# A change to a kernel

A Trainium2 kernel in raw Bass. Each change is traced through the code before it is run; then its result is given, and at the end why.

## The kernel

This version passes the check below. Parts that the changes do not touch are left out, as marked.

~~~python
from contextlib import ExitStack
import numpy as np
import concourse.bass as bass
from concourse import mybir
F32 = mybir.dt.float32
F32R = mybir.dt.float32r
ALU = mybir.AluOpType
ACT = mybir.ActivationFunctionType
AX = mybir.AxisListType
P = 128
SEQS, TOK, DIM = 8, 128, 256
KC = DIM // P
ALL = SEQS * TOK
HALF = ALL // 2
EPS = 1e-5
HEADS, DK, SLOTS = 16, 128, 64
PAIRS = HEADS // 2
GROUPS = SEQS // 2
CLAMP = 32.0
S_RANK = 16
QUAD = 32
C_TRI, C_TRIS, C_ID, C_COS, C_SIN, C_ONE, C_FREQ, C_BEFORE, C_LOW_W, C_LOW_U = 0, 128, 256, 384, 512, 640, 641, 645, 709, 710
C_ALL = C_LOW_U + 1
def constants():
    c = np.zeros((P, C_ALL), np.float32)
    j, t = np.arange(P)[:, None], np.arange(TOK)[None, :]
    c[:, C_TRI:C_TRI + TOK] = j <= t
    c[:, C_TRIS:C_TRIS + TOK] = (j <= t) * np.float32(DK ** -0.5)
    c[:, C_ID:C_ID + P] = np.eye(P)
    freq = (1.0 / 10000.0 ** (np.arange(0, DK, 2, dtype=np.float32) / np.float32(DK))).astype(np.float32)
    angle = (np.arange(TOK, dtype=np.float32)[None, :] * freq[:, None]).astype(np.float32)
    cos, sin = np.cos(angle.astype(np.float64)), np.sin(angle.astype(np.float64))
    c[:, C_COS:C_COS + TOK] = np.concatenate([cos, cos])
    c[:, C_SIN:C_SIN + TOK] = np.concatenate([sin, -sin])
    c[[S_RANK, QUAD + S_RANK], C_ONE] = 1.0
    c[:, C_FREQ:C_FREQ + 4] = [1.0, 10000.0 ** -0.5, 1.0, 10000.0 ** -0.5]
    c[QUAD:2 * QUAD, C_LOW_W] = c[3 * QUAD:, C_LOW_W] = -1.0
    c[2 * QUAD:, C_LOW_U] = -1.0
    e = np.arange(8)
    c[:, C_BEFORE:C_BEFORE + 64] = (e[None, :] < e[:, None]).astype(np.float32).reshape(1, 64)
    return c
FILLS = [("QK", 0), ("ST", 0), ("QK", 1), ("SN", 0), ("QK", 2), ("VG", 0), ("VG", 1), ("QK", 3), ("QK", 4),
    ("SN", 1), ("VG", 2), ("QK", 5), ("QK", 6), ("VG", 3), ("ST", 1), ("VG", 4), ("VG", 5), ("QK", 7), ("VG", 6),
    ("VG", 7), ("CS", 0), ("CS", 1)]
NFILL = len(FILLS)
NDRAIN = NFILL - 2
PLACE = {f: n for n, f in enumerate(FILLS)}
SPREAD = 14
LEAD = 4
def at(i, g):
    return 4 * i + g + 1 + LEAD
def fill_bank(place, attend):
    return place % 8 if place < SPREAD and not attend else place % 2
def last_use(place):
    same = [p for p in range(place) if fill_bank(p, False) == fill_bank(place, False)]
    return max(same, default=None)
def filled(r, f):
    return NFILL * r + PLACE[f] + 1
def drained(r, f):
    return NDRAIN * r + PLACE[f] + 1
PE_ORDER = [("A", 0), ("E", 0), ("A", 1), ("QK", 0), ("ST", 0), ("E", 1), ("T", 0), ("A", 2), ("W", 0), ("QK", 1),
# ... lines 62 to 65 left out
DVE_ORDER = [("A", 0), ("E", 0), ("A", 1), ("SUM", 0), ("QK", 0), ("E", 1), ("W", 0), ("A", 2), ("ST", 0), ("QK", 1),
# ... lines 67 to 69 left out
    ("MS", 3), ("VG", 4), ("VG", 5), ("Y", 1), ("O", 3), ("OT", 2), ("QK", 7), ("OT", 3), ("VG", 6), ("Y", 2),
    ("VG", 7), ("Y", 3)]
ACT_ORDER = [("W2P", 0), ("E", 0), ("T", 0), ("VGHI", 0), ("E", 1), ("O", 0), ("E", 2), ("T", 1), ("VG", 0),
    ("SN", 0), ("VG", 1), ("WOHI", 0), ("T", 2), ("E", 3), ("ST", 0), ("O", 1), ("T", 3), ("OT", 0), ("O", 2),
    ("VG", 2), ("SN", 1), ("VG", 3), ("OT", 1), ("O", 3), ("VG", 4), ("VG", 5), ("OT", 2), ("VG", 6), ("OT", 3),
    ("QKHI", 0), ("ST", 1), ("VG", 7), ("CS", 0), ("CS", 1)]
POOL_ORDER = [("E", 0), ("WO", 0), ("QK", 0), ("VGLO", 0), ("E", 1), ("QK", 1), ("MS", 0), ("E", 2), ("QK", 2),
    ("E", 3), ("WOLO", 0), ("QK", 3), ("SN", 0), ("MS", 1), ("QK", 4), ("MS", 2), ("QK", 5), ("QK", 6), ("MS", 3),
    ("QK", 7), ("SN", 1), ("QKLO", 0)]
PE_LAST = [("A", 0), ("A", 1), ("E", 0), ("A", 2), ("E", 1), ("T", 0), ("A", 3), ("W", 0), ("E", 2), ("T", 1),
    ("O", 0), ("W", 1), ("E", 3), ("O", 1), ("T", 2), ("W", 2), ("T", 3), ("OT", 0), ("O", 2), ("W", 3), ("OT", 1),
    ("Y", 0), ("O", 3), ("Y", 1), ("OT", 2), ("Y", 2), ("OT", 3), ("Y", 3)]
DVE_LAST = [("A", 0), ("A", 1), ("E", 0), ("A", 2), ("SUM", 0), ("E", 1), ("A", 3), ("W", 0), ("SUM", 1), ("E", 2),
    ("W", 1), ("MS", 0), ("E", 3), ("SUM", 2), ("O", 0), ("MS", 1), ("W", 2), ("SUM", 3), ("O", 1), ("OT", 0),
    ("MS", 2), ("W", 3), ("OT", 1), ("Y", 0), ("O", 2), ("N2", 0), ("MS", 3), ("Y", 1), ("OT", 2), ("O", 3),
    ("N2", 1), ("Y", 2), ("OT", 3), ("N2", 2), ("Y", 3), ("N2", 3)]
ACT_LAST = [("WOHI", 0), ("E", 0), ("T", 0), ("E", 1), ("T", 1), ("O", 0), ("E", 2), ("T", 2), ("E", 3), ("O", 1),
    ("T", 3), ("OT", 0), ("O", 2), ("OT", 1), ("O", 3), ("OT", 2), ("OT", 3)]
POOL_LAST = [("WO", 0), ("WOLO", 0), ("E", 0), ("E", 1), ("E", 2), ("MS", 0), ("E", 3), ("MS", 1), ("MS", 2),
    ("MS", 3), ("N2", 0), ("N2", 1), ("N2", 2), ("N2", 3)]
DVE_FIRST = [("QK", 0), ("ST", 0), ("QK", 1), ("SN", 0), ("QK", 2), ("VG", 0), ("VG", 1), ("QK", 3), ("QK", 4),
    ("SN", 1), ("VG", 2), ("QK", 5), ("QK", 6), ("VG", 3), ("ST", 1), ("VG", 4), ("VG", 5), ("QK", 7), ("VG", 6),
    ("VG", 7)]
ACT_FIRST = [("W2P", 0), ("ST", 0), ("VG", 0), ("VG", 1), ("SN", 0), ("VG", 2), ("SN", 1), ("VG", 3), ("VG", 4),
    ("ST", 1), ("VG", 5), ("QKHI", 0), ("VG", 6), ("VG", 7), ("CS", 0), ("CS", 1)]
POOL_FIRST = [("QK", 0), ("QK", 1), ("QK", 2), ("SN", 0), ("QK", 3), ("QK", 4), ("SN", 1), ("QK", 5), ("QK", 6),
    ("QKLO", 0), ("QK", 7)]
PROJECTING = {"QK", "VG", "ST", "SN", "CS", "W2P", "VGHI", "VGLO", "QKHI", "QKLO"}
def turns(orders, i, attend, project, split_qk, split_vg):
    usual, first, last = orders
    order = first if not attend else usual if project else last
    for step, n in order:
        if step in ("QKHI", "QKLO") and not split_qk or step in ("VGHI", "VGLO") and not split_vg:
            continue
        if (project if step in PROJECTING else attend):
            yield step, n
def every_turn(engine, run, before_loop=lambda: None):
    run(-1, attend=False, project=True, split_qk=True, split_vg=False)
    before_loop()
    with engine.Fori(0, PAIRS - 2) as i:
        run(i, attend=True, project=True, split_qk=True, split_vg=True)
    run(PAIRS - 2, attend=True, project=True, split_qk=False, split_vg=True)
    run(PAIRS - 1, attend=True, project=False, split_qk=False, split_vg=False)
def split_product(pe, out, w_hi, w_lo, m_hi, m_lo, first=True, last=True):
    pe.matmul(out, w_hi, m_hi, start=first, stop=False)
    pe.matmul(out, w_hi, m_lo, start=False, stop=False)
    return pe.matmul(out, w_lo, m_hi, start=False, stop=last)
def bank(ps, a, b, k):
    return ps[:, a:b].rearrange("p (k c) -> p k c", k=k)
class Norm:
    def __init__(self, nc, ctx, banks, xs, hn, ht_hi, ht_lo, ident, name):
        sb = lambda n, s: ctx.enter_context(nc.sbuf_tensor(f"{name}_{n}", s, F32))
        sem = lambda n: ctx.enter_context(nc.semaphore(f"{name}_{n}"))
        self.banks, self.xs, self.hn, self.ht_hi, self.ht_lo, self.ident = banks, xs, hn, ht_hi, ht_lo, ident
        self.stats, self.mv = sb("stats", [P, SEQS, 6]), sb("mv", [P, SEQS, 2])
        self.var_eps, self.rstd, self.minus_half = sb("var_eps", [P, SEQS, 1]), sb("rstd", [P, SEQS, 1]), sb("minus_half", [P, SEQS])
        self.stats_done, self.mv_done, self.var_done = sem("stats_done"), sem("mv_done"), sem("var_done")
        self.half_set, self.rstd_done, self.hn_done = sem("half_set"), sem("rstd_done"), sem("hn_done")
        self.turned, self.hi_done, self.lo_done = sem("turned"), sem("hi_done"), sem("lo_done")
    def vector_stats(self, dve, x_in):
        for half in range(2):
            seqs = slice(4 * half, 4 * half + 4)
            dve.wait_ge(x_in[half], 16)
            for b in range(4 * half, 4 * half + 4):
                dve.bn_stats(out=self.stats[:, b, :], in_=self.xs[:, b, :]).then_inc(self.stats_done, 1)
            for b in range(4 * half, 4 * half + 4):
                dve.wait_ge(self.stats_done, b + 1)
                dve.bn_aggr(out=self.mv[:, b, :], in_=self.stats[:, b, :]).then_inc(self.mv_done, 1)
            dve.wait_ge(self.mv_done, 4 * half + 4)
            dve.tensor_scalar(self.var_eps[:, seqs, 0], self.mv[:, seqs, 1], EPS, None, ALU.add).then_inc(self.var_done, 1)
    def vector_norm(self, dve, half):
        dve.wait_ge(self.rstd_done, half + 1)
        for b in range(4 * half, 4 * half + 4):
            dve.tensor_scalar(self.hn[:, b, :], self.xs[:, b, :], self.mv[:, b, 0:1], self.rstd[:, b, 0:1],
                              ALU.subtract, ALU.mult).then_inc(self.hn_done, 1)
    def pool(self, pool):
        pool.memset(self.minus_half[:, :], -0.5).then_inc(self.half_set, 1)
        pool.wait_ge(self.half_set, 1)
        for half in range(2):
            seqs = slice(4 * half, 4 * half + 4)
            pool.wait_ge(self.var_done, half + 1)
            pool.tensor_tensor(self.rstd[:, seqs, 0], self.var_eps[:, seqs, 0], self.minus_half[:, seqs], ALU.pow).then_inc(self.rstd_done, 1)
    def tensor(self, pe, normalised_here=True):
        for half in range(2):
            if normalised_here:
                pe.wait_ge(self.hn_done, 4 * half + 4)
            for kc in range(KC):
                for b in range(4):
                    mm = pe.transpose(self.banks[2 * half + kc][:, b * TOK:(b + 1) * TOK],
                                      self.hn[:, 4 * half + b, kc * P:(kc + 1) * P], self.ident)
                mm.then_inc(self.turned, 1)
    def scalar(self, act):
        for n in range(4):
            half, kc = n // 2, n % 2
            act.wait_ge(self.turned, n + 1)
            act.activation(self.ht_hi[:, kc, half * HALF:(half + 1) * HALF], self.banks[n][:, :], ACT.Copy).then_inc(self.hi_done, 1)
    def vector_low(self, dve, steps=range(4)):
        for n in steps:
            half, kc = n // 2, n % 2
            cols = slice(half * HALF, (half + 1) * HALF)
            dve.wait_ge(self.hi_done, n + 1)
            dve.tensor_tensor(self.ht_lo[:, kc, cols], self.banks[n][:, :], self.ht_hi[:, kc, cols].bitcast(F32),
                              ALU.subtract).then_inc(self.lo_done, 1)
TWO_PI = 2 * np.pi
TWO_PI_HI = 6.28125
ROUNDER = 1.5 * 2 ** 23
class Rotary:
    def __init__(self, nc, ctx, con):
        sb = lambda n, s: ctx.enter_context(nc.sbuf_tensor(f"rotary_{n}", s, F32))
        sem = lambda n: ctx.enter_context(nc.semaphore(f"rotary_{n}"))
        self.con, self.pos = con, sb("pos", [P, SEQS, 2])
        self.angle, self.turns, self.trig = sb("angle", [P, 2, SEQS, 4]), sb("turns", [P, 2, SEQS, 4]), sb("trig", [P, 2, SEQS, 4])
        self.cos, self.sin = sb("cos", [P, SEQS, 4, 2]), sb("sin", [P, SEQS, 4, 2])
        self.pos_in, self.table, self.trig_done, self.tables_done = sem("pos_in"), sem("table"), sem("trig_done"), sem("tables_done")
    def vector_angles(self, dve):
# ... lines 185 to 187 left out
        for c in range(SEQS):
            dve.tensor_tensor(angle[:, 0, c, :].rearrange("p (a f) -> p a f", a=2), pos[:, c, :].unsqueeze(2).to_broadcast([P, 2, 2]),
                              freq, ALU.mult).then_inc(table, 1)
        n = SEQS
        dve.wait_ge(table, n)
        dve.tensor_scalar(angle[:, 1, :, :], angle[:, 0, :, :], np.pi / 2, None, ALU.add).then_inc(table, 1)
        dve.wait_ge(table, n + 1)
        dve.tensor_scalar(turns_[:, :, :, :], angle[:, :, :, :], 1 / TWO_PI, ROUNDER, ALU.mult, ALU.add).then_inc(table, 1)
        dve.wait_ge(table, n + 2)
        dve.tensor_scalar(turns_[:, :, :, :], turns_[:, :, :, :], ROUNDER, None, ALU.subtract).then_inc(table, 1)
        dve.wait_ge(table, n + 3)
        dve.scalar_tensor_tensor(out=angle[:, :, :, :], in0=turns_[:, :, :, :], scalar=-TWO_PI_HI, in1=angle[:, :, :, :],
                                 op0=ALU.mult, op1=ALU.add).then_inc(table, 1)
        dve.wait_ge(table, n + 4)
        dve.scalar_tensor_tensor(out=angle[:, :, :, :], in0=turns_[:, :, :, :], scalar=-(TWO_PI - TWO_PI_HI), in1=angle[:, :, :, :],
                                 op0=ALU.mult, op1=ALU.add).then_inc(table, 1)
        dve.wait_ge(table, n + 5)
        dve.tensor_scalar(angle[:, :, :, :], angle[:, :, :, :], -3.1415925, 3.1415925, ALU.max, ALU.min).then_inc(table, 1)
    def scalar(self, act):
        act.wait_ge(self.table, SEQS + 6)
        act.activation(self.trig[:, :, :, :], self.angle[:, :, :, :], ACT.Sin).then_inc(self.trig_done, 1)
    def vector_tables(self, dve):
        cos, sin, trig = self.cos, self.sin, self.trig
        dve.wait_ge(self.trig_done, 1)
        for c in range(2):
            dve.tensor_copy(cos[:, :, :, c], trig[:, 1, :, :]).then_inc(self.tables_done, 1)
            dve.tensor_scalar(sin[:, :, :, c], trig[:, 0, :, :], 2.0 * c - 1.0, None, ALU.mult).then_inc(self.tables_done, 1)
        dve.wait_ge(self.tables_done, 4)
def slot_attention(nc, banks, xs, hn, ht_hi, ht_lo, con, rotary, early, x_in, a):
    tri, tris = con[:, C_TRI:C_TRI + TOK], con[:, C_TRIS:C_TRIS + TOK]
    ident, cos, sin = con[:, C_ID:C_ID + P], con[:, C_COS:C_COS + TOK], con[:, C_SIN:C_SIN + TOK]
    with ExitStack() as ctx:
        def sb(name, shape, dt=F32):
            return ctx.enter_context(nc.sbuf_tensor("sa_" + name, shape, dt))
        def sem(name):
            return ctx.enter_context(nc.semaphore("sa_" + name))
        qk_raw, vg_raw = sb("qk_raw", [P, KC, 512]), sb("vg_raw", [P, KC, 512])
        qk_hi, qk_lo = sb("qk_hi", [P, KC, 512], F32R), sb("qk_lo", [P, KC, 512], F32R)
        vg_hi, vg_lo = sb("vg_hi", [P, KC, 512], F32R), sb("vg_lo", [P, KC, 512], F32R)
        wo_raw, wo = sb("wo_raw", [P, 2, DIM]), sb("wo", [P, 2, DIM])
        wo_hi, wo_lo = sb("wo_hi", [P, 2, DIM], F32R), sb("wo_lo", [P, 2, DIM], F32R)
        gnorm, half_gnorm = sb("gnorm", [P, 1]), sb("half_gnorm", [P, 1])
        ws1_raw, ws1_hi, ws1_lo = sb("ws1_raw", [P, KC, P]), sb("ws1_hi", [P, KC, P], F32R), sb("ws1_lo", [P, KC, P], F32R)
        ws2_raw, ws2, ws2_pair = sb("ws2_raw", [P, PAIRS, P]), sb("ws2", [P, PAIRS, P], F32R), sb("ws2_pair", [P, P], F32R)
        us = sb("us", [P, ALL], F32R)
        rope_cos, rope_sin = sb("rope_cos", [P, 2, HALF]), sb("rope_sin", [P, 2, HALF])
        qt, kt = sb("qt", [P, 2, ALL]), sb("kt", [P, 2, ALL])
        v, gate, th = sb("v", [P, SEQS, 2 * DK]), sb("gate", [P, SEQS, 2 * DK]), sb("th", [P, 2, 2 * DK])
        u_full = gate[:, 0:4, :].rearrange("p b c -> p (b c)")
        st, sn = sb("st", [P, 2, HALF]), sb("sn", [P, 2, HALF])
        es, es_t = sb("es", [P, SEQS, 2 * SLOTS]), sb("es_t", [P, 2, ALL])
        es_hi, es_lo, tri_r = sb("es_hi", [P, 2, HALF], F32R), sb("es_lo", [P, 2, HALF], F32R), sb("tri_r", [P, TOK], F32R)
# ... lines 240 to 251 left out
        qk_hi_done, qk_lo_done, vg_hi_done, vg_lo_done = sem("qk_hi_done"), sem("qk_lo_done"), sem("vg_hi_done"), sem("vg_lo_done")
        u_ready, u_full_done, us_done = sem("u_ready"), sem("u_full_done"), sem("us_done")
        es_hi_done, es_lo_done, tri_done = sem("es_hi_done"), sem("es_lo_done"), sem("tri_done")
        wo_hi_done, wo_lo_done, ogt_lo_done = sem("wo_hi_done"), sem("wo_lo_done"), sem("ogt_lo_done")
        wo_scaled, zeros_set, half_set, pair_done = sem("wo_scaled"), sem("zeros_set"), sem("half_set"), sem("pair_done")
        fill, drain, summed = sem("fill"), sem("drain"), sem("summed")
        rope_parts, roped, v_done, th_done = sem("rope_parts"), sem("roped"), sem("v_done"), sem("th_done")
        es_t_done, es_done, enz_done = sem("es_t_done"), sem("es_done"), sem("enz_done")
        a_ready, e_ready, t_ready, w_ready = sem("a_ready"), sem("e_ready"), sem("t_ready"), sem("w_ready")
        o_ready, ot_ready, y_ready = sem("o_ready"), sem("ot_ready"), sem("y_ready")
        masked, scaled, topped, shifted = sem("masked"), sem("scaled"), sem("topped"), sem("shifted")
        totalled, eps_done, w2_done, msq_done = sem("totalled"), sem("eps_done"), sem("w2_done"), sem("msq_done")
        og_done, added = sem("og_done"), sem("added")
# ... lines 265 to 271 left out
        def _(sp):
            sp.dma_start(xs[:, 0:4, :], a["x"][0:4].rearrange("b t d -> t b d")).then_inc(x_in[0], 16)
            sp.dma_start(con[:, :], a["constants"]).then_inc(con_in, 16)
            sp.dma_start(xs[:, 4:8, :], a["x"][4:8].rearrange("b t d -> t b d")).then_inc(x_in[1], 16)
            sp.dma_start(rotary.pos[:, :, :], a["pos"].rearrange("b t p -> t b p")).then_inc(rotary.pos_in, 16)
            sp.dma_start(ws1_raw[:, :, :], a["ws1"]).then_inc(ws1_in, 16)
            sp.dma_start(qk_raw[:, :, :], a["wqk"][0]).then_inc(qk_in, 16)
            sp.dma_start(ws2_raw[:, :, :], a["ws2"]).then_inc(ws2_in, 16)
            sp.dma_start(vg_raw[:, :, :], a["wvg"][0]).then_inc(vg_in, 16)
            sp.dma_start(gnorm[:, :], a["g_norm"]).then_inc(gnorm_in, 16)
            sp.dma_start(wo_raw[:, :, :], a["wo"][0]).then_inc(wo_in, 16)
            sp.wait_ge(qk_lo_done, 1)
            sp.dma_start(qk_raw[:, :, :], a["wqk"][1]).then_inc(qk_in, 16)
            sp.wait_ge(vg_lo_done, 1)
            sp.dma_start(vg_raw[:, :, :], a["wvg"][1]).then_inc(vg_in, 16)
            with sp.Fori(0, PAIRS - 2) as i:
                sp.wait_ge(vg_lo_done, i + 2)
                sp.dma_start(vg_raw[:, :, :], a["wvg"][i + 2]).then_inc(vg_in, 16)
                sp.wait_ge(wo_scaled, i + 2)
                sp.dma_start(wo_raw[:, :, :], a["wo"][i + 1]).then_inc(wo_in, 16)
                sp.wait_ge(qk_lo_done, i + 2)
                sp.dma_start(qk_raw[:, :, :], a["wqk"][i + 2]).then_inc(qk_in, 16)
            sp.wait_ge(wo_scaled, PAIRS)
            sp.dma_start(wo_raw[:, :, :], a["wo"][PAIRS - 1]).then_inc(wo_in, 16)
            sp.dma_start(early["wkv"][:, :], a["wkv"]).then_inc(early["par_in"], 16)
            sp.dma_start(early["ctx_all"][:, :, :], a["ctx_t"].rearrange("b c t -> c b t")).then_inc(early["ctx_in"], 16)
        @block.tensor
        def _(pe):
            for s in (a_ready, e_ready, t_ready, w_ready, o_ready, ot_ready, y_ready):
                pe.sem_inc(s, LEAD)
            pe.wait_ge(con_in, 16)
# ... lines 303 to 312 left out
            def run(i, attend, project, split_qk, split_vg):
                r = i + 1
                for step, n in turns((PE_ORDER, PE_ORDER, PE_LAST), i, attend, project, split_qk, split_vg):
                    g = n
                    if step in PROJECTING:
                        place = PLACE[step, n]
                        ps = banks[fill_bank(place, attend)]
                        if not attend:
                            if last_use(place) is not None:
                                pe.wait_ge(drain, last_use(place) + 1)
                        elif place >= 2:
                            pe.wait_ge(drain, NDRAIN * r + place - 1)
                        else:
                            pe.wait_ge(summed, 2 * r - 1 + place)
                    if step == "A":
                        if g % 2 == 0:
                            pe.wait_ge(roped, 8 * i + 4 * (g // 2) + 4)
                        pe.wait_ge(masked, at(i, g - 1))
                        for u in range(4):
                            b, h = 2 * g + u // 2, u % 2
                            mm = pe.matmul(ps_a[:, u * TOK:(u + 1) * TOK], kt[:, h, b * TOK:(b + 1) * TOK],
                                           qt[:, h, b * TOK:(b + 1) * TOK], start=True, stop=True)
                        mm.then_inc(a_ready, 1)
                    elif step == "E":
                        pe.wait_ge(masked, at(i, g))
# ... lines 338 to 363 left out
                    elif step == "O":
                        pe.wait_ge(w2_done, at(i, g))
                        pe.wait_ge(v_done, 8 * i + 2 * g + 2)
                        pe.wait_ge(og_done, at(i, g - 2))
                        for u in range(4):
# ... lines 369 to 432 left out
        def _(dve):
# ... lines 434 to 454 left out
            def run(i, attend, project, split_qk, split_vg):
                r = i + 1
                for step, n in turns((DVE_ORDER, DVE_FIRST, DVE_LAST), i, attend, project, split_qk, split_vg):
# ... lines 458 to 477 left out
                    elif step == "SUM":
# ... lines 479 to 482 left out
                        dve.scalar_tensor_tensor(out=eps_t2[:, g, :], in0=total[:, g, :], scalar=EPS, in1=total[:, g, :],
                                                 op0=ALU.mult, op1=ALU.mult).then_inc(eps_done, 1)
                    elif step == "W":
                        dve.wait_ge(w_ready, at(i, g))
                        dve.wait_ge(o_ready, at(i, g - 2))
                        dve.tensor_tensor(w2t[:, s, :, :], bank(ps_w, 0, 512, 4),
                                          tri.unsqueeze(1).to_broadcast([P, 4, TOK]), ALU.mult).then_inc(w2_done, 1)
                    elif step == "MS":
                        dve.wait_ge(squared, at(i, g))
                        dve.wait_ge(eps_done, at(i, g))
                        dve.wait_ge(rms_done, at(i, g - 2))
                        dve.scalar_tensor_tensor(out=msq[:, s, :], in0=ss[:, s, :], scalar=1.0 / DK, in1=eps_t2[:, g, :],
                                                 op0=ALU.mult, op1=ALU.add).then_inc(msq_done, 1)
                    elif step == "O":
                        dve.wait_ge(rms_done, at(i, g))
                        dve.wait_ge(drain, drained(i, ("VG", 2 * g + 1)))
                        dve.wait_ge(ot_ready, at(i, g - 2))
                        for u in range(4):
# ... lines 501 to 510 left out
                    elif step == "Y":
                        dve.wait_ge(y_ready, at(i, g))
                        dve.wait_ge(added, at(i, g - 1))
                        dve.tensor_tensor(xs[:, 2 * g:2 * g + 2, :], bank(ps_y, 0, 512, 2), xs[:, 2 * g:2 * g + 2, :],
                                          ALU.add).then_inc(added, 1)
                    elif step == "N2":
                        dve.wait_ge(added, at(i, g))
                        for b in range(2 * g, 2 * g + 2):
                            dve.bn_stats(out=stats2[:, b, :], in_=xs[:, b, :]).then_inc(stats2_done, 1)
                        for b in range(2 * g, 2 * g + 2):
                            dve.wait_ge(stats2_done, b + 1)
                            dve.bn_aggr(out=early["mv"][:, b, :], in_=stats2[:, b, :]).then_inc(mv2_done, 1)
                        dve.wait_ge(mv2_done, 2 * g + 2)
                        dve.tensor_scalar(var2[:, 2 * g:2 * g + 2], early["mv"][:, 2 * g:2 * g + 2, 1], EPS, None, ALU.add).then_inc(var2_done, 1)
                    elif step == "QK":
                        if attend or n >= 2:
                            dve.wait_ge(roped, 8 * r + n - 1)
                        cos4 = cos.unsqueeze(1).to_broadcast([P, 4, TOK])
                        sin4 = sin.unsqueeze(1).to_broadcast([P, 4, TOK])
                        psv = bank(ps, 0, 512, 4)
                        rs = rope_sin[:, s, :].rearrange("p (b t) -> p b t", b=4)
                        dve.tensor_tensor(rope_cos[:, s, :].rearrange("p (b t) -> p b t", b=4), psv, cos4, ALU.mult)
                        dve.tensor_tensor(rs[0:64], psv[64:128], sin4[64:128], ALU.mult)
                        dve.tensor_tensor(rs[64:128], psv[0:64], sin4[0:64], ALU.mult).then_inc(drain, 1)
                    elif step == "VG":
                        dve.wait_ge(th_done, 8 * r + n + 1)
                        if attend:
                            dve.wait_ge(og_done, at(i, n // 2))
                        dve.scalar_tensor_tensor(out=gate[:, n, :], in0=th[:, s, :], scalar=1.0, in1=ps[:, 256:512],
                                                 op0=ALU.add, op1=ALU.mult).then_inc(drain, 1)
                    elif step in ("ST", "SN"):
                        dst, done = (st, es_t_done) if step == "ST" else (sn, es_done)
                        if attend:
                            dve.wait_ge(done, 2 * r + n - 1)
                        dve.tensor_scalar(dst[:, n, :], ps[:, :], -CLAMP, CLAMP, ALU.max, ALU.min).then_inc(drain, 1)
            every_turn(dve, run, before_loop=lambda: (rotary.vector_angles(dve), rotary.vector_tables(dve)))
        @block.scalar
        def _(act):
# ... lines 549 to 563 left out
            def run(i, attend, project, split_qk, split_vg):
                r = i + 1
                for step, n in turns((ACT_ORDER, ACT_FIRST, ACT_LAST), i, attend, project, split_qk, split_vg):
# ... lines 567 to 572 left out
                    if step == "W2P":
                        if attend:
                            act.wait_ge(fill, filled(i, ("SN", 1)))
                        act.activation(ws2_pair[:, :], ws2[:, r, :].bitcast(F32), ACT.Copy).then_inc(pair_done, 1)
                    elif step == "VGHI":
# ... lines 578 to 649 left out
        def _(pool):
# ... lines 651 to 661 left out
            pool.wait_ge(gnorm_in, 16)
            pool.tensor_scalar(half_gnorm[:, :], gnorm[:, :], 0.5, None, ALU.mult).then_inc(half_set, 1)
            pool.wait_ge(half_set, 2)
            def run(i, attend, project, split_qk, split_vg):
                r = i + 1
                for step, n in turns((POOL_ORDER, POOL_FIRST, POOL_LAST), i, attend, project, split_qk, split_vg):
                    g, s = n, n % 2
                    if step == "QK":
                        c, h, dst = n // 4, n % 4 // 2, (qt, kt)[n % 2]
                        pool.wait_ge(drain, drained(r, ("QK", n)))
                        if attend:
                            pool.wait_ge(a_ready, at(i, 2 * c + 1))
                        pool.tensor_tensor(dst[:, h, c * HALF:(c + 1) * HALF], rope_cos[:, s, :], rope_sin[:, s, :],
                                           ALU.add).then_inc(roped, 1)
                    elif step == "E":
                        pool.wait_ge(exp_done, at(i, g))
                        pool.wait_ge(enz_done, 2 * i + g // 2 + 1)
                        pool.wait_ge(t_ready, at(i, g - 2))
                        pool.tensor_tensor(qe[:, s, :, :], ex[:, s, :, :],
                                           enz[:, 2 * g:2 * g + 2, :].rearrange("p b (h m) -> p (b h) m", h=2), ALU.mult).then_inc(qe_done, 1)
                    elif step == "MS":
                        pool.wait_ge(msq_done, at(i, g))
# ... lines 684 to 691 left out
                    elif step == "WO":
                        pool.wait_ge(wo_in, 16 * i + 16)
                        pool.wait_ge(wo_hi_done, i + 1)
                        pool.tensor_tensor(wo[:, :, :], wo_raw[:, :, :], half_gnorm[:, 0:1].unsqueeze(2).to_broadcast([P, 2, DIM]),
                                           ALU.mult).then_inc(wo_scaled, 1)
                    elif step == "WOLO":
                        pool.wait_ge(wo_hi_done, i + 2)
# ... lines 699 to 710 left out
XHEADS, XDIM, CTX = 32, 8, 128
STACK = 32
XV = XDIM + 1
HG = XHEADS // 4
LEAD_B = 3
GT_KV, GT_H, GT_Q, GT_K, GT_QT, NG = 0, 1, 2, 3, 5, 7
G_ACT = {GT_H: 0, 3: 1, 4: 2, 5: 3, 6: 4}
G_DVE = {GT_KV: 0, GT_Q: 1}
X_PE = [("L2", 0), ("L2", 1), ("L1", 0), ("G", 0), ("L1", 1), ("AV", 0), ("L2", 2), ("L2", 3), ("AV", 1), ("G", 1),
# ... lines 720 to 722 left out
X_DVE = [("H", 0), ("L1", 0), ("L1", 1), ("G", 0), ("L1", 2), ("L1", 3), ("DV", 0), ("L1", 4), ("L1", 5), ("G", 2),
    ("L1", 6), ("L1", 7), ("DV", 1), ("NEG", 0), ("KD", 0), ("OUT", 0), ("S3", 0), ("M", 1), ("HN", 0), ("KD", 1)]
X_ACT = [("L2", 0), ("L2", 1), ("V", 0), ("L2", 2), ("L2", 3), ("SPLIT", 0), ("L2", 4), ("AC", 0), ("G", 1),
    ("L2", 5), ("L2", 6), ("HI", 0), ("L2", 7), ("AC", 1), ("G", 3), ("HI", 1), ("G", 4), ("AT", 0), ("M", 0),
    ("G", 5), ("G", 6), ("M", 1)]
X_POOL = [("CTX", 0), ("ROT", 0), ("LO", 0), ("SPLIT", 0), ("ROT", 1), ("BIAS", 0), ("LO", 1), ("S3", 0)]
STAGE_B, STAGE_C = {"L1", "NEG", "M", "SPLIT"}, {"L2", "AV", "AC", "AB", "DV", "AT", "OUT", "S3", "HN"}
def done(b, n=0, k=1):
    return k * (b + LEAD_B) + n + 1
def sequences(engine, run):
    run(-2, 1, "A")
    run(-1, 2, "AB")
    with engine.Fori(0, SEQS - 4, 3) as b:
        for s in range(3):
            run(b + s, s, "ABC")
    run(SEQS - 2, 0, "BC")
    run(SEQS - 1, 1, "C")
def stage_steps(order, turn, s, stages):
    for step, n in order:
        stage = "B" if step in STAGE_B else "C" if step in STAGE_C else "A"
        ahead = "CBA".index(stage)
        if stage in stages:
            yield step, n, turn + ahead, (s + ahead) % 3
def cross_attention(nc, banks, xs, hn, con, rotary, early, w, a):
    ident = con[:, C_ID:C_ID + P]
    with ExitStack() as ctx:
        def sb(name, shape, dt=F32):
            return ctx.enter_context(nc.sbuf_tensor("xa_" + name, shape, dt))
        def sem(name):
            return ctx.enter_context(nc.semaphore("xa_" + name))
# ... lines 753 to 759 left out
        stack = sb("stack", [P, 4, XHEADS, STACK])
        kt, qt = sb("kt", [P, 3, HG, TOK], F32R), sb("qt", [P, HG, TOK], F32R)
# ... lines 762 to 766 left out
        cos, sin = rotary.cos, rotary.sin
# ... lines 768 to 779 left out
        g_act, exp_done, v_done, hi_done, att_t_done = [sem(n) for n in ("g_act", "exp_done", "v_done", "hi_done", "att_t_done")]
# ... lines 781 to 784 left out
        def _(sp):
            sp.dma_start(wq[:, :, :], a["xwq"]).then_inc(wq_in, 16)
            sp.dma_start(wout[:, :, :], a["wout"]).then_inc(wout_in, 16)
            sp.dma_start(bout[:, :], a["bout"].to_broadcast([P, DIM])).then_inc(bout_in, 16)
            sp.dma_start(w["w13_raw"][:, :, :, :], a["w13"]).then_inc(w["w13_in"], 16)
            sp.dma_start(w["gate_raw"][:, :, :], a["gate"]).then_inc(w["gate_in"], 16)
            sp.dma_start(w["w2"][:, :, :], a["w2"]).then_inc(w["w2_in"], 16)
# ... lines 792 to 795 left out
            def turn_stack(ps, which, half):
                for j in range(4):
                    hg = 4 * half + j
                    mm = pe.transpose(ps[:, j * TOK:(j + 1) * TOK],
                                      stack[:, which, 4 * hg:4 * hg + 4, :].rearrange("p h c -> p (h c)"), ident)
                return mm
# ... lines 802 to 984 left out
            def high_of_expert(e):
                act.activation(w["w13_hi"][:, :, e, :], w["w13_raw"][:, :, e, :], ACT.Copy).then_inc(w["w_hi_done"], 1)
# ... lines 987 to 1053 left out
            def low_of_expert(e):
                pool.wait_ge(w["w_hi_done"], e + 1)
                pool.tensor_tensor(w["w13_lo"][:, :, e, :], w["w13_raw"][:, :, e, :], w["w13_hi"][:, :, e, :].bitcast(F32), ALU.subtract)
# ... lines 1057 to 1092 left out
EXPERTS, HID, TOPK = 8, 128, 2
NE = EXPERTS + 1
def feed_forward(nc, banks, xs, hn, ht_hi, ht_lo, con, w, a, out):
    ident = con[:, C_ID:C_ID + P]
    with ExitStack() as ctx:
        def sb(name, shape, dt=F32):
            return ctx.enter_context(nc.sbuf_tensor("ff_" + name, shape, dt))
        def sem(name):
            return ctx.enter_context(nc.semaphore("ff_" + name))
# ... lines 1102 to 1108 left out
        up, silu_done, hid_done, turned, hid_t_done, down, added, stored = [
            sem(n) for n in ("up", "silu_done", "hid_done", "turned", "hid_t_done", "down", "added", "stored")]
# ... lines 1111 to 1116 left out
        def tile(t, b):
            return SEQS * t + b + 1
        @block.sync
        def _(sp):
            for c in range(4):
                sp.wait_ge(added, c + 1)
                sp.dma_start(out[2 * c:2 * c + 2].rearrange("b t d -> t b d"), xs[:, 2 * c:2 * c + 2, :]).then_inc(stored, 16)
            sp.wait_ge(stored, 4 * 16)
# ... lines 1125 to 1128 left out
            def route(half):
                pe.wait_ge(norm.lo_done, 2 * half + 2)
                cols = slice(half * HALF, (half + 1) * HALF)
                for kc in range(KC):
                    mm = split_product(pe, ps_rt[half][0:EXPERTS, :], w["gate_hi"][:, kc, :], w["gate_lo"][:, kc, :],
                                       ht_hi[:, kc, cols], ht_lo[:, kc, cols], kc == 0, kc == KC - 1)
                mm.then_inc(routed_t, 1)
            def route_back(half):
                pe.wait_ge(route_t_done, half + 1)
                for b in range(4):
                    at_ = (4 * half + b) * EXPERTS
                    mm = pe.transpose(ps_r[:, at_:at_ + EXPERTS], route_t[:, half, b * TOK:(b + 1) * TOK], ident[0:EXPERTS, 0:EXPERTS])
                mm.then_inc(routed, 1)
            def turn_over(t, b):
                pe.wait_ge(hid_done, tile(t, b))
                if not (isinstance(t, int) and t == 0 and b < 2):
                    pe.wait_ge(hid_t_lo_done, tile(t, b - 2))
                pe.transpose(ps_t[b % 2][:, 0:TOK], hid[:, b % 2, :], ident).then_inc(turned, 1)
            def project(t, b):
                if b == 0:
                    pe.wait_ge(w2_lo_done, t + 1)
                    if isinstance(t, int) and t == 0:
                        pe.wait_ge(exp_done, 1)
                pe.wait_ge(hid_t_lo_done, tile(t, b))
                out_b, first = ps_y[b // 2][:, b % 2 * DIM:(b % 2 + 1) * DIM], isinstance(t, int) and t == 0 and b % 2 == 0
                pe.matmul(out_b, hid_t[:, b % 2, :], w2_hi[:, t, :], start=first, stop=False, skip_group_check=True)
                pe.matmul(out_b, hid_t[:, b % 2, :], w2_lo[:, t, :], start=False, stop=False, skip_group_check=True)
                pe.matmul(out_b, hid_t_lo[:, b % 2, :], w2_hi[:, t, :], start=False, stop=False, skip_group_check=True).then_inc(down, 1)
# ... lines 1157 to 1194 left out
            def hidden(t, b):
                dve.wait_ge(silu_done, tile(t, b))
                if not (isinstance(t, int) and t == 0 and b < 2):
                    dve.wait_ge(turned, tile(t, b - 2))
                dve.scalar_tensor_tensor(out=hid[:, b % 2, :], in0=ps_u[b % 2][:, HID:2 * HID], scalar=scale[:, t, b:b + 1],
                                         in1=act_out[:, b % 2, :], op0=ALU.mult, op1=ALU.mult).then_inc(hid_done, 1)
            def low(t, b):
                dve.wait_ge(hid_t_done, tile(t, b))
                dve.tensor_tensor(hid_t_lo[:, b % 2, :], ps_t[b % 2][:, 0:TOK], hid_t[:, b % 2, :].bitcast(F32),
                                  ALU.subtract).then_inc(hid_t_lo_done, 1)
            def run(t, first):
                for b in range(SEQS):
                    hidden(t, b)
                    if b >= 2:
                        low(t, b - 2)
                    elif not first:
                        low(t - 1, b + 6)
                    if first and 4 <= b < 7:
                        rank_piece(b - 4)
                if first:
                    dve.wait_ge(scale_done, 1)
            def link(ins, n):
                ins.then_inc(step_done, 1)
                dve.wait_ge(step_done, n)
            def compare(seqs):
                for b in seqs:
                    own = score[:, b, :].unsqueeze(2).to_broadcast([P, EXPERTS, EXPERTS])
                    other = score[:, b, :].unsqueeze(1).to_broadcast([P, EXPERTS, EXPERTS])
                    dve.tensor_tensor(above[:, b, :, :], other, own, ALU.is_gt)
                    ins = dve.tensor_tensor(same[:, b, :, :], other, own, ALU.is_equal)
                return ins
# ... lines 1226 to 1256 left out
            def w2_high(e):
                act.activation(w2_hi[:, e, :], w["w2"][:, e, :], ACT.Copy).then_inc(w2_hi_done, 1)
            w2_high(0)
            def exponential():
                act.wait_ge(routed, 2)
                act.activation(one_plus[:, :, :], ps_r[:, 0:SEQS * EXPERTS].rearrange("p (b e) -> p b e", b=SEQS), ACT.Exp,
                               scale=-1.0).then_inc(exp_done, 1)
            def silu(t, b):
                act.wait_ge(up, tile(t, b))
                if not (isinstance(t, int) and t == 0 and b < 2):
                    act.wait_ge(hid_done, tile(t, b - 2))
                act.activation(act_out[:, b % 2, :], ps_u[b % 2][:, 0:HID], ACT.Silu, scale=scale[:, t, b:b + 1]).then_inc(silu_done, 1)
            def keep(t, b):
                act.wait_ge(turned, tile(t, b))
                if not (isinstance(t, int) and t == 0 and b < 2):
                    act.wait_ge(down, tile(t, b - 2))
                act.activation(hid_t[:, b % 2, :], ps_t[b % 2][:, 0:TOK], ACT.Copy).then_inc(hid_t_done, 1)
# ... lines 1274 to 1296 left out
        def _(pool):
            for e in range(NE):
                pool.wait_ge(w2_hi_done, e + 1)
                pool.tensor_tensor(w2_lo[:, e, :], w["w2"][:, e, :], w2_hi[:, e, :].bitcast(F32), ALU.subtract).then_inc(w2_lo_done, 1)
def decoder_layer(nc, a, out):
    with ExitStack() as ctx:
        def sb(name, shape, dt=F32):
            return ctx.enter_context(nc.sbuf_tensor(name, shape, dt))
        banks = [ctx.enter_context(nc.psum_tensor(f"bank{n}", [P, 512], F32)) for n in range(8)]
        xs = sb("xs", [P, SEQS, DIM])
        hn = sb("hn", [P, SEQS, DIM])
        ht_hi, ht_lo = sb("ht_hi", [P, KC, ALL], F32R), sb("ht_lo", [P, KC, ALL], F32R)
        con = sb("con", [P, C_ALL])
        x_in = [ctx.enter_context(nc.semaphore(f"x_in{n}")) for n in range(2)]
        rotary = Rotary(nc, ctx, con)
        early = dict(
            wkv=sb("wkv", [P, 2 * DIM]), ctx_all=sb("ctx_all", [P, SEQS, TOK]),
            par_in=ctx.enter_context(nc.semaphore("par_in")), ctx_in=ctx.enter_context(nc.semaphore("ctx_in")),
            mv=sb("mv", [P, SEQS, 2]), rstd=sb("rstd", [P, SEQS, 1]))
        slot_attention(nc, banks, xs, hn, ht_hi, ht_lo, con, rotary, early, x_in, a)
        w = dict(
# ... lines 1318 to 1321 left out
            w13_in=ctx.enter_context(nc.semaphore("w13_in")), gate_in=ctx.enter_context(nc.semaphore("gate_in")),
            w2_in=ctx.enter_context(nc.semaphore("w2_in")), w_hi_done=ctx.enter_context(nc.semaphore("w_hi_done")))
        cross_attention(nc, banks, xs, hn, con, rotary, early, w, a)
        feed_forward(nc, banks, xs, hn, ht_hi, ht_lo, con, w, a, out)
def layouts(i):
    def rows(m):
        return m.reshape(KC, P, -1).transpose(1, 0, 2)
    def heads(m):
        return rows(m).reshape(P, KC, PAIRS, 2, DK).transpose(2, 0, 1, 3, 4)
# ... lines 1331 to 1337 left out
    w1 = np.concatenate([i["L0_ffn_sw1"][None], i["L0_ffn_w1"]])
    w3 = np.concatenate([i["L0_ffn_sw3"][None], i["L0_ffn_w3"]])
    w2 = np.concatenate([i["L0_ffn_sw2"][None], i["L0_ffn_w2"]])
    return {
        "x": i["x"],
        "constants": constants(),
        "wqk": np.stack([q, k], axis=4).reshape(PAIRS, P, KC, 512),
        "wvg": np.stack([v, g], axis=3).reshape(PAIRS, P, KC, 512),
        "ws1": ws1,
        "ws2": ws2,
        "g_norm": i["L0_attn_g_norm_weight"].reshape(P, 1),
        "wo": i["L0_attn_Wo"].T.reshape(PAIRS, 2, P, DIM).transpose(0, 2, 1, 3),
        "pos": i["fside_BxSx2_0"],
# ... lines 1351 to 1359 left out
def kernel(**inputs):
    import numpy as _np
    import concourse.bacc as _bacc
    from concourse import mybir as _mybir
    from concourse.bass_utils import run_bass_kernel_spmd as _run
    nc = _bacc.Bacc("TRN2", target_bir_lowering=False, num_devices=1)
    arrays = {n: _np.ascontiguousarray(m) for n, m in layouts({n: _np.asarray(m) for n, m in inputs.items()}).items()}
    handles = {n: nc.dram_tensor(f"in_{n}", m.shape, _mybir.dt.from_np(m.dtype), kind="ExternalInput").ap() for n, m in arrays.items()}
    out = nc.dram_tensor("out", (SEQS, TOK, DIM), F32, kind="ExternalOutput").ap()
    decoder_layer(nc, handles, out)
    r = _run(nc, [{f"in_{n}": m for n, m in arrays.items()}], core_ids=[0])
    return r.results[0]["out"]
~~~

## The check

Each version is built for the chip and then run in the instruction-level simulator with its race detector on. The run must end, and the outputs must be finite and agree with the reference within bounds. A version can fail by a data race, a semaphore race, a deadlock, NaN or inf, wrong values, a read of memory that it has not written, or a refusal by the build. The simulator fills memory that was never written with NaN and refuses most reads of bytes that still belong to an earlier tile.

## Change 1, to the kernel above

~~~diff
--- before.py
+++ after.py
@@ -20,7 +20,8 @@
 S_RANK = 16
 QUAD = 32
 C_TRI, C_TRIS, C_ID, C_COS, C_SIN, C_ONE, C_FREQ, C_BEFORE, C_LOW_W, C_LOW_U = 0, 128, 256, 384, 512, 640, 641, 645, 709, 710
-C_ALL = C_LOW_U + 1
+C_MINUS_SIN = C_LOW_U + 1
+C_ALL = C_MINUS_SIN + TOK
 def constants():
     c = np.zeros((P, C_ALL), np.float32)
     j, t = np.arange(P)[:, None], np.arange(TOK)[None, :]
@@ -31,7 +32,8 @@
     angle = (np.arange(TOK, dtype=np.float32)[None, :] * freq[:, None]).astype(np.float32)
     cos, sin = np.cos(angle.astype(np.float64)), np.sin(angle.astype(np.float64))
     c[:, C_COS:C_COS + TOK] = np.concatenate([cos, cos])
-    c[:, C_SIN:C_SIN + TOK] = np.concatenate([sin, -sin])
+    c[:, C_SIN:C_SIN + TOK] = np.concatenate([sin, sin])
+    c[:, C_MINUS_SIN:C_MINUS_SIN + TOK] = -np.concatenate([sin, sin])
     c[[S_RANK, QUAD + S_RANK], C_ONE] = 1.0
     c[:, C_FREQ:C_FREQ + 4] = [1.0, 10000.0 ** -0.5, 1.0, 10000.0 ** -0.5]
     c[QUAD:2 * QUAD, C_LOW_W] = c[3 * QUAD:, C_LOW_W] = -1.0
@@ -73,8 +75,7 @@
     ("SN", 0), ("VG", 1), ("WOHI", 0), ("T", 2), ("E", 3), ("ST", 0), ("O", 1), ("T", 3), ("OT", 0), ("O", 2),
     ("VG", 2), ("SN", 1), ("VG", 3), ("OT", 1), ("O", 3), ("VG", 4), ("VG", 5), ("OT", 2), ("VG", 6), ("OT", 3),
     ("QKHI", 0), ("ST", 1), ("VG", 7), ("CS", 0), ("CS", 1)]
-POOL_ORDER = [("E", 0), ("WO", 0), ("QK", 0), ("VGLO", 0), ("E", 1), ("QK", 1), ("MS", 0), ("E", 2), ("QK", 2),
-    ("E", 3), ("WOLO", 0), ("QK", 3), ("SN", 0), ("MS", 1), ("QK", 4), ("MS", 2), ("QK", 5), ("QK", 6), ("MS", 3),
+POOL_ORDER = [("E", 0), ("WO", 0), ("VGLO", 0), ("E", 1), ("QK", 1), ("MS", 0), ("E", 2), ("E", 3), ("WOLO", 0), ("QK", 3), ("SN", 0), ("MS", 1), ("MS", 2), ("QK", 5), ("MS", 3),
     ("QK", 7), ("SN", 1), ("QKLO", 0)]
 PE_LAST = [("A", 0), ("A", 1), ("E", 0), ("A", 2), ("E", 1), ("T", 0), ("A", 3), ("W", 0), ("E", 2), ("T", 1),
     ("O", 0), ("W", 1), ("E", 3), ("O", 1), ("T", 2), ("W", 2), ("T", 3), ("OT", 0), ("O", 2), ("W", 3), ("OT", 1),
@@ -92,8 +93,7 @@
     ("VG", 7)]
 ACT_FIRST = [("W2P", 0), ("ST", 0), ("VG", 0), ("VG", 1), ("SN", 0), ("VG", 2), ("SN", 1), ("VG", 3), ("VG", 4),
     ("ST", 1), ("VG", 5), ("QKHI", 0), ("VG", 6), ("VG", 7), ("CS", 0), ("CS", 1)]
-POOL_FIRST = [("QK", 0), ("QK", 1), ("QK", 2), ("SN", 0), ("QK", 3), ("QK", 4), ("SN", 1), ("QK", 5), ("QK", 6),
-    ("QKLO", 0), ("QK", 7)]
+POOL_FIRST = [("QK", 1), ("SN", 0), ("QK", 3), ("SN", 1), ("QK", 5), ("QKLO", 0), ("QK", 7)]
 PROJECTING = {"QK", "VG", "ST", "SN", "CS", "W2P", "VGHI", "VGLO", "QKHI", "QKLO"}
 def turns(orders, i, attend, project, split_qk, split_vg):
     usual, first, last = orders
@@ -215,7 +215,8 @@
         dve.wait_ge(self.tables_done, 4)
 def slot_attention(nc, banks, xs, hn, ht_hi, ht_lo, con, rotary, early, x_in, a):
     tri, tris = con[:, C_TRI:C_TRI + TOK], con[:, C_TRIS:C_TRIS + TOK]
-    ident, cos, sin = con[:, C_ID:C_ID + P], con[:, C_COS:C_COS + TOK], con[:, C_SIN:C_SIN + TOK]
+    ident, cos = con[:, C_ID:C_ID + P], con[:, C_COS:C_COS + TOK]
+    signed_sin = con[:, C_SIN:C_SIN + TOK], con[:, C_MINUS_SIN:C_MINUS_SIN + TOK]
     with ExitStack() as ctx:
         def sb(name, shape, dt=F32):
             return ctx.enter_context(nc.sbuf_tensor("sa_" + name, shape, dt))
@@ -230,7 +231,8 @@
         ws1_raw, ws1_hi, ws1_lo = sb("ws1_raw", [P, KC, P]), sb("ws1_hi", [P, KC, P], F32R), sb("ws1_lo", [P, KC, P], F32R)
         ws2_raw, ws2, ws2_pair = sb("ws2_raw", [P, PAIRS, P]), sb("ws2", [P, PAIRS, P], F32R), sb("ws2_pair", [P, P], F32R)
         us = sb("us", [P, ALL], F32R)
-        rope_cos, rope_sin = sb("rope_cos", [P, 2, HALF]), sb("rope_sin", [P, 2, HALF])
+        rope_cos, rope_sin = sb("rope_cos", [P, 2, 2, HALF]), sb("rope_sin", [P, 2, 2, HALF])
+        turned = hn[:, :, :].rearrange("p (m c b) d -> p m c (b d)", m=2, c=2)
         qt, kt = sb("qt", [P, 2, ALL]), sb("kt", [P, 2, ALL])
         v, gate, th = sb("v", [P, SEQS, 2 * DK]), sb("gate", [P, SEQS, 2 * DK]), sb("th", [P, 2, 2 * DK])
         u_full = gate[:, 0:4, :].rearrange("p b c -> p (b c)")
@@ -255,7 +257,7 @@
         wo_hi_done, wo_lo_done, ogt_lo_done = sem("wo_hi_done"), sem("wo_lo_done"), sem("ogt_lo_done")
         wo_scaled, zeros_set, half_set, pair_done = sem("wo_scaled"), sem("zeros_set"), sem("half_set"), sem("pair_done")
         fill, drain, summed = sem("fill"), sem("drain"), sem("summed")
-        rope_parts, roped, v_done, th_done = sem("rope_parts"), sem("roped"), sem("v_done"), sem("th_done")
+        rope_sum, roped, v_done, th_done = sem("rope_sum"), sem("roped"), sem("v_done"), sem("th_done")
         es_t_done, es_done, enz_done = sem("es_t_done"), sem("es_done"), sem("enz_done")
         a_ready, e_ready, t_ready, w_ready = sem("a_ready"), sem("e_ready"), sem("t_ready"), sem("w_ready")
         o_ready, ot_ready, y_ready = sem("o_ready"), sem("ot_ready"), sem("y_ready")
@@ -284,15 +286,30 @@
             sp.dma_start(qk_raw[:, :, :], a["wqk"][1]).then_inc(qk_in, 16)
             sp.wait_ge(vg_lo_done, 1)
             sp.dma_start(vg_raw[:, :, :], a["wvg"][1]).then_inc(vg_in, 16)
+            def place(r, m, attended):
+                c, dst = m // 2, (qt, kt)[m % 2]
+                sp.wait_ge(rope_sum, 4 * r + m + 1)
+                if attended:
+                    sp.wait_ge(a_ready, at(r - 1, 2 * c + 1))
+                for h in range(2):
+                    for half in range(2):
+                        sp.dma_start(dst[64 * half:64 * half + 64, h, c * HALF:(c + 1) * HALF],
+                                     turned[64 * h:64 * h + 64, m % 2, half, :]).then_inc(roped, 16)
+            for m in range(4):
+                place(0, m, False)
             with sp.Fori(0, PAIRS - 2) as i:
                 sp.wait_ge(vg_lo_done, i + 2)
                 sp.dma_start(vg_raw[:, :, :], a["wvg"][i + 2]).then_inc(vg_in, 16)
                 sp.wait_ge(wo_scaled, i + 2)
                 sp.dma_start(wo_raw[:, :, :], a["wo"][i + 1]).then_inc(wo_in, 16)
+                for m in range(4):
+                    place(i + 1, m, True)
                 sp.wait_ge(qk_lo_done, i + 2)
                 sp.dma_start(qk_raw[:, :, :], a["wqk"][i + 2]).then_inc(qk_in, 16)
             sp.wait_ge(wo_scaled, PAIRS)
             sp.dma_start(wo_raw[:, :, :], a["wo"][PAIRS - 1]).then_inc(wo_in, 16)
+            for m in range(4):
+                place(PAIRS - 1, m, True)
             sp.dma_start(early["wkv"][:, :], a["wkv"]).then_inc(early["par_in"], 16)
             sp.dma_start(early["ctx_all"][:, :, :], a["ctx_t"].rearrange("b c t -> c b t")).then_inc(early["ctx_in"], 16)
         @block.tensor
@@ -326,7 +343,7 @@
                             pe.wait_ge(summed, 2 * r - 1 + place)
                     if step == "A":
                         if g % 2 == 0:
-                            pe.wait_ge(roped, 8 * i + 4 * (g // 2) + 4)
+                            pe.wait_ge(roped, 64 * (4 * i + 2 * (g // 2) + 2))
                         pe.wait_ge(masked, at(i, g - 1))
                         for u in range(4):
                             b, h = 2 * g + u // 2, u % 2
@@ -523,15 +540,15 @@
                         dve.wait_ge(mv2_done, 2 * g + 2)
                         dve.tensor_scalar(var2[:, 2 * g:2 * g + 2], early["mv"][:, 2 * g:2 * g + 2, 1], EPS, None, ALU.add).then_inc(var2_done, 1)
                     elif step == "QK":
-                        if attend or n >= 2:
-                            dve.wait_ge(roped, 8 * r + n - 1)
+                        m, half = n // 2, n % 2
+                        if half == 0 and (attend or n >= 4):
+                            dve.wait_ge(rope_sum, 4 * r + m - 1)
                         cos4 = cos.unsqueeze(1).to_broadcast([P, 4, TOK])
-                        sin4 = sin.unsqueeze(1).to_broadcast([P, 4, TOK])
+                        sin4 = signed_sin[half].unsqueeze(1).to_broadcast([P, 4, TOK])
                         psv = bank(ps, 0, 512, 4)
-                        rs = rope_sin[:, s, :].rearrange("p (b t) -> p b t", b=4)
-                        dve.tensor_tensor(rope_cos[:, s, :].rearrange("p (b t) -> p b t", b=4), psv, cos4, ALU.mult)
-                        dve.tensor_tensor(rs[0:64], psv[64:128], sin4[64:128], ALU.mult)
-                        dve.tensor_tensor(rs[64:128], psv[0:64], sin4[0:64], ALU.mult).then_inc(drain, 1)
+                        dve.tensor_tensor(rope_cos[:, m % 2, half, :].rearrange("p (b t) -> p b t", b=4), psv, cos4, ALU.mult)
+                        dve.tensor_tensor(rope_sin[:, m % 2, 1 - half, :].rearrange("p (b t) -> p b t", b=4), psv, sin4,
+                                          ALU.mult).then_inc(drain, 1)
                     elif step == "VG":
                         dve.wait_ge(th_done, 8 * r + n + 1)
                         if attend:
@@ -667,12 +684,12 @@
                 for step, n in turns((POOL_ORDER, POOL_FIRST, POOL_LAST), i, attend, project, split_qk, split_vg):
                     g, s = n, n % 2
                     if step == "QK":
-                        c, h, dst = n // 4, n % 4 // 2, (qt, kt)[n % 2]
+                        m = n // 2
                         pool.wait_ge(drain, drained(r, ("QK", n)))
-                        if attend:
-                            pool.wait_ge(a_ready, at(i, 2 * c + 1))
-                        pool.tensor_tensor(dst[:, h, c * HALF:(c + 1) * HALF], rope_cos[:, s, :], rope_sin[:, s, :],
-                                           ALU.add).then_inc(roped, 1)
+                        if attend or m >= 2:
+                            pool.wait_ge(roped, 64 * (4 * r + m - 1))
+                        pool.tensor_tensor(turned[:, m % 2, :, :], rope_cos[:, m % 2, :, :], rope_sin[:, m % 2, :, :],
+                                           ALU.add).then_inc(rope_sum, 1)
                     elif step == "E":
                         pool.wait_ge(exp_done, at(i, g))
                         pool.wait_ge(enz_done, 2 * i + g // 2 + 1)
@@ -1341,7 +1358,7 @@
     return {
         "x": i["x"],
         "constants": constants(),
-        "wqk": np.stack([q, k], axis=4).reshape(PAIRS, P, KC, 512),
+        "wqk": np.stack([q, k], axis=3).reshape(PAIRS, P, KC, 2, 2, 2, DK // 2).transpose(0, 1, 2, 3, 5, 4, 6).reshape(PAIRS, P, KC, 512),
         "wvg": np.stack([v, g], axis=3).reshape(PAIRS, P, KC, 512),
         "ws1": ws1,
         "ws2": ws2,
~~~

### Trace

1. Hunks in order.
- Constants: `C_MINUS_SIN = 711`, `C_ALL = 839`. The sine table becomes +sin on all partitions, with a second table of −sin.
- `POOL_ORDER`, `POOL_FIRST`: only the odd QK steps remain.
- Views: `signed_sin` is a pair of views of `con`.
- Buffers: `rope_cos` and `rope_sin` double to [P,2,2,512]. `turned` is a view of `hn` as [P,2,2,512].
- Semaphores: `rope_parts` is replaced by `rope_sum`.
- Sync queue: `place` issues four DMAs per m from `turned` to `qt`/`kt`, each `.then_inc(roped, 16)`.
- PE step A waits for `64 * (4 * i + 2 * (g // 2) + 2)`.
- DVE QK: two multiplies in place of three.
- Pool QK: one sum per m into `turned`, incrementing `rope_sum`.
- `layouts`: the `wqk` columns are permuted.

2. Does the column order match the rotation? The old stack at axis 4 gave h, q/k, d. The new one gives q/k, h, d, and the transpose then gives q/k, half, h, 64. Column chunk n%4 is therefore 2·(q/k)+half, and its partition is 64h+d. With m = n//2 = 2c+(q/k), `(qt, kt)[m % 2]` and `c = m // 2` agree. Half 0 is x1: `rope_cos[..,0]` = x1·cos and `rope_sin[..,1]` = x1·sin. Half 1 is x2: `rope_cos[..,1]` = x2·cos and `rope_sin[..,0]` = −x2·sin. The sums are x1cos−x2sin and x2cos+x1sin, as before. The DMA moves partitions 64h..64h+63 of `turned[.., half]` to partitions 64·half.. of head h. Values close. The fill matmuls' lines are left out.

3. Tables and shapes. `constants()` fills columns 711..838, `con` is [P, C_ALL], and one DMA loads it all, so −sin is written before use. `hn` [P,8,256] splits into m=2, c=2, b=2, so (b d)=512=HALF. Pool's operands are SBUF only. DVE has one PSUM input and one SBUF input per multiply. Each DMA moves 64 partitions with the partition in dim 0. Space grows by about 8.5 KiB per partition; the total cannot be formed because sizes are left out.

4. Does `turned` overwrite `hn` while the norm still needs it? m=0 covers `hn[:, 0:4]` and m=1 covers `hn[:, 4:8]`. Pool's first write waits `drained(0, ("QK", 1))`, which follows a PE fill. The PE set-up lines are left out; `Norm.tensor` transposes both halves in one call, and matmuls complete in program order, so transposes placed before the fills are complete. No printed line in this phase reads `hn` later.

5. `rope_cos`/`rope_sin` reuse. For r=0, m=2 (n=4), DVE waits `rope_sum` ≥ 1, which is Pool's m=0. For r=1, m=0 it waits ≥ 3, which is r=0's m=2. For r=7, m=3 it waits ≥ 30, which is r=7's m=1. Only Pool increments `rope_sum`, in order, so each count names one sum. Half 1 writes after half 0 on the same queue. Pool reads after the drain of the odd n, which counts the even n too. Closed by `dve.wait_ge(rope_sum, 4 * r + m - 1)`.

6. Do the queues stall? In turn i, SP waits for VGLO and WO, both early in `POOL_ORDER`, then for `rope_sum`, then for `a_ready` at(i,1) or at(i,3), then for `qk_lo_done`. Pool's QK 5 needs m=0's DMAs, which need QK 1 and A 1. Its QK 7 needs m=1's DMAs, which need the same A. Neither depends on a later SP wait. At r=7 `place` follows the `wo` load, whose WO belongs to turn 6. At r=0 no `a_ready` wait is needed. No cycle appears in the printed lines.

7. Overwriting `qt`/`kt`: for r=1, m=0 SP waits `a_ready` at(0,1), and for m=2 it waits at(0,3). PE increments once per step A, so the old columns have been read. This side closes.

8. Is `roped` an unambiguous count? Each m adds 4·16 = 64. At r=0, Pool has no `roped` wait for m=0 or m=1. SP does `place(0, 0, False)` after `rope_sum` ≥ 1 and `place(0, 1, False)` after `rope_sum` ≥ 2. Between them SP does not wait for the first four DMAs. Eight DMAs, worth 128, may thus be in flight on one semaphore.

9. Pool at m=2 (QK 5) waits `64 * (4 * r + m - 1)` = 64, intended as "m=0's four copies are done". The count 64 can also be 48 from m=0 and 16 from m=1, or all 64 from m=1. The Trainium skill, DMA: Bandwidth & Descriptors, states that each copy's engines post +1 separately, that completion is not FIFO per issuing engine, and that two DMAs in flight on one semaphore can satisfy a wait meant for the first. Does another line order m=0 before m=1? DVE's `rope_sum` wait says that Pool's sum is done, not the DMA. PE's step A does not run at r=0. SP's next wait is again on `rope_sum`. Nothing orders them.

10. Consequence: Pool may write `turned[:, 0]` while m=0's copies still read it. The memory hazard follows from the ambiguous wait.

11. PE's A 0 at turn 0 waits 128 for m=0 and m=1. By then m=2's copies may be in flight, since Pool's m=2 needs only 64, so they can stand in for m=1's and PE may read `kt` unwritten. A 2 waits 256, the total of r=0; r=1's first copy cannot be issued before `a_ready` at(0,1), but A 1 may run before m=3 lands. Pool's r=1, m=0 sum waits 64·3 while m=2 and m=3 are both in flight. A middle trip, r=4, m=2, waits 64·17 with m=0 and m=1 open. The pattern recurs at every r, up to r=7.

12. Ranking: arithmetic, layout, slot reuse of the rope buffers and queue order all close. The open place is `roped`, first met at Pool's wait for 64 at r=0, m=2, which m=0's or m=1's increments can both meet. The unordered accesses to `turned` and `kt` follow from it. In ordinary timing m=0's copies probably end early, so values and the end of the run would look right; a race check on the semaphore should object first. The forecast is a semaphore race.

Verdict before the run: it fails with a semaphore race (chance of passing: 20 in 100).

### Result

The version failed with a semaphore race.

~~~text
SemaphoreRace: Pool (I-2813) waits for semaphore $149 sa_roped >= 64, which can be met by SP (I-67) (incremented it to 16), SP (I-68) (incremented it to 32), SP (I-69) (incremented it to 48), SP (I-70) (incremented it to 64) and also by SP (I-70) (incremented it to 64), SP (I-72) (incremented it to 80), SP (I-73) (incremented it to 96), SP (I-74) (incremented it to 112): on hardware the wait may pass after either.
~~~

## Trying a fix

Step 9 found this: Pool's wait for `sa_roped` >= 64 is m=2's; SP I-67 to I-70 are m=0's copies, I-72 to I-74 come from m=1. Each half of `turned` needs its own count, for Pool and for the PE waits of step 11.

~~~diff
--- before.py
+++ after.py
@@ -258,5 +258,6 @@
         wo_scaled, zeros_set, half_set, pair_done = sem("wo_scaled"), sem("zeros_set"), sem("half_set"), sem("pair_done")
         fill, drain, summed = sem("fill"), sem("drain"), sem("summed")
-        rope_sum, roped, v_done, th_done = sem("rope_sum"), sem("roped"), sem("v_done"), sem("th_done")
+        rope_sum, v_done, th_done = sem("rope_sum"), sem("v_done"), sem("th_done")
+        roped = [sem(f"roped{n}") for n in range(2)]
         es_t_done, es_done, enz_done = sem("es_t_done"), sem("es_done"), sem("enz_done")
         a_ready, e_ready, t_ready, w_ready = sem("a_ready"), sem("e_ready"), sem("t_ready"), sem("w_ready")
@@ -295,5 +296,5 @@
                     for half in range(2):
                         sp.dma_start(dst[64 * half:64 * half + 64, h, c * HALF:(c + 1) * HALF],
-                                     turned[64 * h:64 * h + 64, m % 2, half, :]).then_inc(roped, 16)
+                                     turned[64 * h:64 * h + 64, m % 2, half, :]).then_inc(roped[m % 2], 16)
             for m in range(4):
                 place(0, m, False)
@@ -344,5 +345,6 @@
                     if step == "A":
                         if g % 2 == 0:
-                            pe.wait_ge(roped, 64 * (4 * i + 2 * (g // 2) + 2))
+                            for n_sum in range(2):
+                                pe.wait_ge(roped[n_sum], 64 * (2 * i + g // 2 + 1))
                         pe.wait_ge(masked, at(i, g - 1))
                         for u in range(4):
@@ -688,5 +690,5 @@
                         pool.wait_ge(drain, drained(r, ("QK", n)))
                         if attend or m >= 2:
-                            pool.wait_ge(roped, 64 * (4 * r + m - 1))
+                            pool.wait_ge(roped[m % 2], 64 * (2 * r + m // 2))
                         pool.tensor_tensor(turned[:, m % 2, :, :], rope_cos[:, m % 2, :, :], rope_sin[:, m % 2, :, :],
                                            ALU.add).then_inc(rope_sum, 1)
~~~

Each semaphore now serves one half of `turned`. Its next four copies wait for a `rope_sum` that follows Pool's wait for the previous four, so uncounted increments come after the counted ones for both waiters. Pool's r=1, m=0 waits for 128; PE's A 0 and A 2 at turn 0 wait for 64 and 128 on each. One semaphore more is used. The main risk is a second fault in left-out lines, such as another use of `hn`. Chance of passing: 85 in 100.

The patched version passed the check.

The pass confirms that the semaphore race is gone and that no left-out line clashes with the patched counts in the simulator; the patched version was not run on a chip. The patch cures the fault; the three hunks that use the split semaphore were tested only together, in one passing run. It gives up one more semaphore and a second wait in PE's steps A 0 and A 2, while the copies of both halves of `turned` may still overlap.

## Why change 1 failed

The deciding rule is on the Trainium skill's DMA page: completion is not FIFO per issuing engine, and two DMAs in flight on one semaphore can fill each other's count. Before the change Pool alone raised `roped`, once per sum and in its own order, so each count named one finished sum.

A chip can be harmed: the page reports stale reads on trn2 from this pattern. The version that failed here was not run on a chip.

The trace in hindsight. The forecast was right. Steps 8 and 9 decided it: eight copies on one semaphore, and a wait whose count either group can help to fill.

Steps 2, 4 and 6 lean on left-out lines: the fill matmuls, the place of the transposes, and the starting value behind `wo_scaled`. Step 12's remark that m=0's copies "probably end early" is a guess. The patched version keeps the layout, the `hn` reuse and the queue order, so in the simulator those doubts close. Step 11's hazard at PE's wait for 128 is likewise removed there: PE waits for 64 on each semaphore.

To carry over. When a change moves a buffer through DMAs that share one semaphore, list for each wait which copies can be in flight; if a later group is ordered neither after the wait nor after the landing of the copies that the wait counts, the count does not say that the earlier group landed. Order the later group after one of the two, or give each in-flight slot its own semaphore. In the patched version m=2's copies may be issued before PE's A 0 has passed its wait for 64, and this is safe because they follow Pool's wait for m=0's copies.
